# A change to a kernel

A Trainium2 kernel in raw Bass. Each change is traced through the code before it is run; then its result is given, and at the end why.

## The inputs

The reference program's inputs, by name, type and shape:

~~~text
L0_attn_hidden_states: float32 [16, 256, 128]
L0_attn_Wq: float32 [128, 128]
L0_attn_bq: float32 [128]
L0_attn_Wk: float32 [128, 128]
L0_attn_bk: float32 [128]
L0_attn_Wv: float32 [128, 128]
L0_attn_bv: float32 [128]
L0_attn_Wfq: float32 [128, 128]
L0_attn_bfq: float32 [128]
L0_attn_Wfk: float32 [128, 128]
L0_attn_bfk: float32 [128]
L0_ffn_norm_scale: float32 [128]
L0_ffn_gate_w: float32 [32, 128]
L0_ffn_gate_b: float32 [32]
L0_ffn_w1: float32 [32, 256, 128]
L0_ffn_b1: float32 [32, 256]
L0_ffn_w2: float32 [32, 128, 128]
L0_ffn_b2: float32 [32, 128]
~~~

## The kernel

This version passes the check below. Parts that the changes do not touch are left out, as marked.

~~~python
from contextlib import ExitStack
import concourse.bass as bass
from concourse import mybir
P = 128
H = 128
NTOK = 4096
NTILE = NTOK // P
NCHUNK = 2
CT = NTILE // NCHUNK
NE = 32
TOPK = 4
PAIRS = CT * TOPK
GT = 4
EW = 3 * H
ST = -(-(CT * TOPK + NE - 1) // (2 * GT)) * 2 * GT
NG = ST // GT
GW = GT * H
SLOTS = ST * P
NB = CT // 2
NHEAD = 16
HD = H // NHEAD
EPS = 1e-5
LIMIT = 7.0
NPHASE = 2 * NCHUNK
NRG = CT // GT
CG = 4
NCG = CT // CG
KVW = H + NHEAD
NGF = NCHUNK * NG
COMB_A = NGF - CT
COMB_B = 2
CTB = CT * 5 // 8
STORE_LAG = 5
ALU = mybir.AluOpType
ACT = mybir.ActivationFunctionType
F32 = mybir.dt.float32
BF16 = mybir.dt.bfloat16
I32 = mybir.dt.int32
U32 = mybir.dt.uint32
X_AXIS = mybir.AxisListType.X
def sweep(eng, lead, n, tail, body, cut=None, late=None, steps=2):
    for k in range(lead):
        body(k, k % 2, k // 2)
    for first, stop, run in ((lead, cut or n, body), (cut or n, n, late)):
        if first < stop:
            assert (stop - first) % steps == 0 and first % 2 == 0
            with eng.Fori(0, (stop - first) // steps) as i:
                for j in range(steps):
                    run(i * steps + (first + j), j % 2, i * (steps // 2) + (first + j) // 2)
    for k in range(n, n + tail):
        (late or body)(k, k % 2, k // 2)
def live(k, lag, n):
    return not isinstance(k, int) or 0 <= k - lag < n
def wait_count(eng, sem, count):
    if not isinstance(count, int) or count > 0:
        eng.wait_ge(sem, count)
def build(nc, x, wq, bq, wk, bk, wvT, bv, wfqT, bfq, wfkT, bfk,
          nscale, gwT, gate_b, w12T, b1, b2, out, xs, ys):
    with ExitStack() as ctx:
        def sb(name, shape, dt=F32):
            return ctx.enter_context(nc.sbuf_tensor(name, shape, dt))
        def sem(name):
            return ctx.enter_context(nc.semaphore(name))
        X = sb("X", [P, NTILE * H])
        U = sb("U", [P, NTILE * H])
        W = sb("W", [P, NE * EW])
        YG = sb("YG", [P, PAIRS, H])
# ... lines 68 to 78 left out
        before = sb("before", [P, P], BF16)
# ... lines 80 to 127 left out
        eid = sb("eid", [1, NCHUNK * ST], I32)
# ... lines 129 to 150 left out
        PS = ctx.enter_context(nc.psum_tensor("PS", [P, 8, 512], F32))
        TP = [PS[:, 0, :], PS[:, 1, :]]
        H1 = [PS[:, 2:4, :].rearrange("p a n -> p (a n)"), PS[:, 4:6, :].rearrange("p a n -> p (a n)")]
        HT = PS[:, 6, :]
        YP = PS[:, 7, :]
        LOG = [PS[:, 2, 0:GT * NE], PS[:, 5, 0:GT * NE]]
        RANK = PS[:, 3, :]
        CNT = PS[0:NE, 4, 0:1]
        SPAN = PS[0:NE, 4, 2:3]
        BASE = PS[:, 4, 4:4 + NE]
        EID = PS[0:1, 4, 64:64 + ST]
        KV = PS[:, 6, 0:H + 2]
        CTX = PS[:, 7, 0:2 * KVW].rearrange("p (a n) -> p a n", a=2)
# ... lines 164 to 180 left out
        base_done = sem("base_done")
# ... lines 182 to 185 left out
        b2_added = sem("b2_added")
# ... lines 187 to 248 left out
        ZW = PAIRS // 2 * H
        NZ = SLOTS * H // (P * ZW)
        assert NZ * P * ZW == SLOTS * H
        NROUTER, NB12, NATTN, NW = 3, 3 + TOPK, 7 + 3, 1
        NCONST = 20
        def w1_pair(k):
            return W[:, bass.ds(k * (2 * EW), 2 * EW)].rearrange("p (e n) -> p e n", n=EW)[:, :, 0:2 * H]
        block = ctx.enter_context(nc.Block())
        @block.sync
        def _(sp):
# ... lines 259 to 290 left out
            def experts(f):
                def load(c, k, r):
                    wait_count(sp, x_turned, k + (f * NGF + c * NG - 1))
                    sp.dma_start(xrow[:, r, :], xs_v[c][bass.ds(k, 1)].rearrange("g p n -> (g p) n"))\
                        .then_inc(xrow_loaded[r], 16)
                def store(c, k, r):
                    sp.wait_ge(yrow_ready, k + (f * NGF + c * NG + 1))
                    sp.dma_start(ys_v[c][bass.ds(k, 1)].rearrange("g p n -> (g p) n"), yrow[:, r, :])\
                        .then_inc(yrow_stored[r], 16)
                lead = STORE_LAG + 1
                for c in range(NCHUNK):
                    sp.wait_ge(scattered[c], 16 * PAIRS * (f + 1))
                    for k in range(lead):
                        load(c, k, k % 2)
                        if k >= STORE_LAG:
                            store(c, k - STORE_LAG, (k - STORE_LAG) % 2)
                        elif c:
                            store(c - 1, NG + k - STORE_LAG, (k - STORE_LAG) % 2)
                    with sp.Fori(0, (NG - lead) // 2) as i:
                        for r in range(2):
                            load(c, i * 2 + (lead + r), r)
                            store(c, i * 2 + (lead + r - STORE_LAG), (r + STORE_LAG) % 2)
                for k in range(NG - STORE_LAG, NG):
                    store(NCHUNK - 1, k, k % 2)
            for f in range(2):
                experts(f)
            for c in range(NCHUNK):
                for g in range(NCG):
                    sp.wait_ge(b2_added, NCHUNK * NRG + c * NRG + (g + 1) * CG // GT)
                    sp.wait_ge(combined, PAIRS * (NCHUNK + c) + CG * TOPK * (g + 1))
                    t = c * CT + g * CG
                    sp.dma_start(out_v[c * NCG + g], X[:, t * H:(t + CG) * H].rearrange("p (t h) -> p t h", h=H))\
                        .then_inc(out_stored, 16)
            sp.wait_ge(out_stored, 16 * NCHUNK * NCG)
        @block.gpsimd
        def _(pool):
            made = [0]
            def step(ins):
                made[0] += 1
                ins.then_inc(const_step, 1)
# ... lines 331 to 339 left out
            step(g.memset(ones[:], 1.0))
            step(g.iota(expert_no[:], [[1, NE]], base=0, channel_multiplier=0, allow_small_or_imprecise_dtypes=True))
            step(g.iota(slot_no[:], [[1, ST]], base=0, channel_multiplier=0, allow_small_or_imprecise_dtypes=True))
            step(g.iota(steps128[:], [[P, CT]], base=0, channel_multiplier=0, allow_small_or_imprecise_dtypes=True))
            pool.wait_ge(const_step, made[0])
            step(g.affine_select(out=ident[:], in_=ident[:], compare_op=ALU.not_equal, fill=1.0, base=0,
# ... lines 346 to 365 left out
            def rest():
                wait_count(pool, rested, rests[0])
                rests[0] += 1
                g.memset(spread[:], 0.0).then_inc(rested, 1)
# ... lines 370 to 386 left out
            def gather(ph):
                c = ph % NCHUNK
                for r in range(2):
                    pool.wait_ge(yrow_stored[r], 16 * (NG // 2) * (ph + 1))
                if ph == 0:
                    for d in range(NCHUNK):
# ... lines 393 to 411 left out
        def _(act):
            a = nc.scalar
            def normalise(n):
                act.wait_ge(var_ready, n + 1)
                a.activation(vq[:], vq[:], ACT.Sqrt).then_inc(std_ready, 1)
            def route(ph, n):
                c = ph % NCHUNK
                normalise(n)
                act.wait_ge(norm_ready, n + 1)
                if ph >= NCHUNK:
                    act.wait_ge(scattered[c], 16 * PAIRS * (ph // NCHUNK))
                def rows(first, stop):
                    for t in range(first, stop):
                        i = (c * CT + t) * H
                        a.activation(U[:, i:i + H], X[:, i:i + H], ACT.Identity, scale=rs[:, CT + t:CT + t + 1],
                                     bias=nshift[:, t:t + 1]).then_inc(u_done, 1)
                rows(0, GT + 2)
                if ph == 0:
                    act.wait_ge(router_loaded, 16 * NROUTER)
                for q in range(NRG):
                    Q = ph * NRG + q
                    act.wait_ge(uT_done, Q + 1)
                    wait_count(act, logits_done, Q - 1)
                    a.activation(tT[:, q % 2, :], TP[q % 2], ACT.Copy, scale=scale_col[:, 0:1]).then_inc(tT_done, 1)
                    if q == 0:
                        rows(GT + 2, CT // 2)
                act.wait_ge(res_ready, ph + 1)
                for t in range(CT):
                    xt = X[:, (c * CT + t) * H:(c * CT + t + 1) * H]
                    if t < CT // 2:
                        act.wait_ge(u_done, CT // 2 * ph + t + 1)
                    else:
                        act.wait_ge(u2_done, CT // 2 * (ph - 1) + t + 1)
                    a.activation(xt, xt, ACT.Identity, scale=bscale[:, t:t + 1], bias=bshift[:, t:t + 1])\
                        .then_inc(base_done, 1)
                act.wait_ge(dlog_ready, ph + 1)
                a.activation(elog[:], dlog[:], ACT.Exp).then_inc(elog_ready, 1)
            def experts(f):
                g0 = f * NGF
                def step(k, r, m):
                    s = 1 - r
                    if live(k, 0, NGF):
                        act.wait_ge(x_turned, k + (g0 + 1))
                        wait_count(act, h1_done, k + (g0 - 1))
                        a.activation(xT[:, r, :], TP[r], ACT.Copy, bias=1.0).then_inc(xT_ready, 1)
                    if live(k, 4, NGF):
                        act.wait_ge(y_done, k + (g0 - 3))
                        wait_count(act, yrow_stored[r], (m + (g0 // 2 - 2)) * 16)
                        a.activation(yrow[:, r, :], YP, ACT.Copy).then_inc(yrow_ready, 1)
                    if live(k, 3, NGF):
                        act.wait_ge(hid_turned, k + (g0 - 2))
                        wait_count(act, y_done, k + (g0 - 4))
                        a.activation(hidT[:, s, :], HT, ACT.Copy).then_inc(hidT_ready, 1)
                    if live(k, 1, NGF):
                        act.wait_ge(glu_ready, k + g0)
                        wait_count(act, hid_ready, k + (g0 - 2))
                        a.activation(swish[:, s, :], glu[:, s, :], ACT.Gelu_apprx_sigmoid).then_inc(swish_ready, 1)
                sweep(act, 8, NGF, 4, step, steps=4)
            def attention(c, n):
                n0 = c * NB
                normalise(n)
                act.wait_ge(norm_ready, n + 1)
                def norm_rows(k, s):
                    wait_count(act, a_turned, k + (n0 - 1))
                    for i in range(2):
                        t = k * 2 + i
                        a.activation(arow[:, s, i * H:(i + 1) * H], X[:, bass.ds((t + c * CT) * H, H)], ACT.Identity,
                                     scale=rs[:, bass.ds(t, 1)], bias=nshift[:, bass.ds(t, 1)]).then_inc(arow_ready, 1)
                def step(k, r, m):
                    s = 1 - r
                    if live(k, -1, NB):
                        norm_rows(k + 1, s)
                    if live(k, 0, NB):
                        act.wait_ge(a_turned, k + (n0 + 1))
                        wait_count(act, qkv_done, k + (n0 - 1))
                        a.activation(aT[:, r, :], PS[:, 0, 0:2 * H], ACT.Copy).then_inc(aT_ready, 1)
                    if live(k, 2, NB):
                        act.wait_ge(q_turned, k + (n0 - 1))
                        wait_count(act, ctx_done, k + (n0 - 3))
                        a.activation(qT[:, r, :], PS[:, 1, 0:2 * H], ACT.Copy).then_inc(qT_ready, 1)
                    if live(k, 1, NB):
                        act.wait_ge(nmax_ready, k + n0)
                        wait_count(act, kv_done, k + (n0 - 2))
                        for i in range(4):
                            a.activation(esm[:, s, i, :], PS[:, 2 + 2 * s + i // 2, (i % 2) * H:(i % 2 + 1) * H], ACT.Exp,
                                         bias=nmax[:, s, i:i + 1], accum_out=ssum[:, s, i:i + 1]).then_inc(esm_ready, 1)
                    if c == 0 and live(k, 1, NB):
                        act.wait_ge(srec_ready, k + n0)
                        for i in range(2):
                            a.activation(vext[:, s, i, 0:H], PS[:, 2 + 2 * s + i, 2 * H:3 * H], ACT.Copy,
                                         scale=vext[:, s, i, H:H + 1]).then_inc(v_copied, 1)
                norm_rows(0, 0)
                sweep(act, 4, NB - 2, 5, step)
            for c in range(NCHUNK):
                route(c, c)
            def shifted_w1(k, r, m):
                act.wait_ge(shift_done, k + 1)
                a.activation(w1_pair(k), PS[:, 2 + r, :].rearrange("p (e n) -> p e n", e=2), ACT.Copy).then_inc(w_ready, 1)
            sweep(act, 0, NE // 2, 0, shifted_w1)
            def add_b2(f):
                for n in range(f * NCHUNK * NRG, (f + 1) * NCHUNK * NRG):
                    act.wait_ge(b2_turned, n + 1)
                    wait_count(act, b2_done, n - 1)
                    a.activation(xT[:, n % 2, :], TP[n % 2], ACT.Copy).then_inc(b2_copied, 1)
            add_b2(0)
            experts(0)
            for c in range(NCHUNK):
                attention(c, NCHUNK + 2 * c)
                route(NCHUNK + c, NCHUNK + 2 * c + 1)
            experts(1)
            add_b2(1)
        @block.vector
        def _(dve):
            v = nc.vector
            linked = [0]
            def link(ins):
                linked[0] += 1
                ins.then_inc(chain, 1)
                dve.wait_ge(chain, linked[0])
            def stats(t, c):
                v.bn_stats(st[:, bass.ds(t * 6, 6)], X[:, bass.ds(t * H, H)]).then_inc(stats_done[c], 1)
            def normalise(c, done, n, rows):
                dve.wait_ge(stats_done[c], CT * done)
                s6 = st[:, c * CT * 6:(c + 1) * CT * 6].rearrange("p (t s) -> p s t", s=6)
                linked[0] += 2
                v.tensor_tensor(sum2[:], s6[:, 1, :], s6[:, 4, :], ALU.add).then_inc(chain, 1)
                v.tensor_tensor(dif[:], s6[:, 1, :], s6[:, 4, :], ALU.subtract).then_inc(chain, 1)
                link(v.tensor_tensor(var[:], s6[:, 2, :], s6[:, 5, :], ALU.add))
                link(v.scalar_tensor_tensor(dif[:], dif[:], 0.25, dif[:], ALU.mult, ALU.mult))
                link(v.scalar_tensor_tensor(var[:], var[:], 1.0 / H, dif[:], ALU.mult, ALU.add))
                link(v.tensor_scalar(vq[:, 0:CT], var[:], EPS, None, ALU.add))
                v.scalar_tensor_tensor(vq[:, CT:2 * CT], vq[:, 0:CT], EPS, var[:], ALU.mult, ALU.add)\
                    .then_inc(var_ready, 1)
                dve.wait_ge(std_ready, n + 1)
                link(v.reciprocal(rs[:], vq[:]))
                v.scalar_tensor_tensor(nshift[:], sum2[:], -0.5, rs[:, rows], ALU.mult, ALU.mult)\
                    .then_inc(norm_ready, 1)
            def route(ph, n, between=None):
                c = ph % NCHUNK
                normalise(c, 1 if ph < NCHUNK else 3, n, slice(CT, 2 * CT))
                link(v.tensor_scalar(bscale[:], rs[:, 0:CT], 0.5, 1.0, ALU.mult, ALU.add))
                v.scalar_tensor_tensor(bshift[:], sum2[:], -0.25, rs[:, 0:CT], ALU.mult, ALU.mult).then_inc(res_ready, 1)
# ... lines 554 to 566 left out
                for q in range(NRG):
                    Q = ph * NRG + q
# ... lines 569 to 602 left out
                def begins(first, stop):
                    link(v.tensor_tensor(where[:, first * NE:stop * NE].rearrange("p (t e) -> p t e", e=NE),
                                         RANK[:, first * NE:stop * NE].rearrange("p (t e) -> p t e", e=NE),
                                         base[:].rearrange("p (o e) -> p o e", o=1)
                                         .broadcast_to([P, stop - first, NE]), ALU.add))
                def slots(first, stop):
                    n = stop - first
                    pr = slice(first * TOPK, stop * TOPK)
                    ch = chosen[:, (c * CT + first) * TOPK * NE:(c * CT + stop) * TOPK * NE]
                    pl = place[:, first * TOPK * NE:stop * TOPK * NE]
                    link(v.tensor_tensor(pl.rearrange("p (t k e) -> p t k e", k=TOPK, e=NE),
                                         ch.rearrange("p (t k e) -> p t k e", k=TOPK, e=NE),
                                         where[:, first * NE:stop * NE].rearrange("p (t o e) -> p t o e", o=1, e=NE)
                                         .broadcast_to([P, n, TOPK, NE]), ALU.mult))
                    with nc.allow_low_precision(reason="one integer and zeros"):
                        link(v.tensor_reduce(pos[:, pr], pl.rearrange("p (t e) -> p t e", e=NE), X_AXIS, ALU.add))
                def slots_to_rows(first, stop):
                    pr = slice(first * TOPK, stop * TOPK)
                    link(v.tensor_scalar(pos_a[:, pr], pos[:, pr], P - 1, 2, ALU.bitwise_and, ALU.logical_shift_left))
                    link(v.tensor_scalar(pos_b[:, pr], pos[:, pr], 7, GT - 1, ALU.logical_shift_right, ALU.bitwise_and))
                    link(v.tensor_tensor(pos_a[:, pr], pos_a[:, pr], pos_b[:, pr], ALU.bitwise_or))
                    link(v.tensor_scalar(pos_b[:, pr], pos[:, pr], 9, 9, ALU.logical_shift_right, ALU.logical_shift_left))
                    v.tensor_tensor(row[:, c * PAIRS + first * TOPK:c * PAIRS + stop * TOPK], pos_a[:, pr], pos_b[:, pr],
                                    ALU.bitwise_or).then_inc(rows_ready, stop - first)
                def tile_experts():
                    dve.wait_ge(eid_done, ph + 1)
                    v.tensor_scalar(eid[:, c * ST:(c + 1) * ST], EID, float(NE - 1), float(EW), ALU.min, ALU.mult)\
                        .then_inc(route_done, 1)
                def end():
                    v.tensor_scalar(ended[:], slot_no[:], span[:, 0:1], None, ALU.is_ge).then_inc(ended_ready, 1)
                def rows(first, stop):
                    slots(first, stop)
                    slots_to_rows(first, stop)
# ... lines 636 to 646 left out
                def weights():
                    dve.wait_ge(elog_ready, ph + 1)
                    el = elog[:].rearrange("p (t k) -> p t k", k=TOPK)
                    link(v.tensor_reduce(esum[:], el, X_AXIS, ALU.add))
                    link(v.reciprocal(erec[:], esum[:]))
                    link(v.scalar_tensor_tensor(wtop[:, c * PAIRS:(c + 1) * PAIRS].rearrange("p (t k) -> p t k", k=TOPK),
                                                el, 0.5, erec[:].rearrange("p (t o) -> p t o", o=1).broadcast_to(tk),
                                                ALU.mult, ALU.mult))
                return slots, slots_to_rows, weights
            def split(src, rest, dst):
                link(v.tensor_copy(dst[:], src[:]))
                link(v.tensor_tensor(rest[:], src[:], dst[:], ALU.subtract))
                for q in (1, 2):
                    link(v.tensor_copy(dst[NE * q:NE * q + NE, :], rest[NE * q:NE * q + NE, :]))
                link(v.tensor_tensor(rest[64:96, :], rest[64:96, :], dst[64:96, :], ALU.subtract))
                v.tensor_copy(dst[64:96, :], rest[64:96, :]).then_inc(bias_ready, 1)
            class Combine:
                def __init__(self, t, r, m, c, f):
                    self.t, self.r, self.m, self.c, self.f, self.ph = t, r, m, c, f, f * NCHUNK + c
                def add(self, j):
                    t, base = self.t, PAIRS * self.ph
                    if j == 0:
                        dve.wait_ge(gathered[self.r], (self.m + (self.ph * CT // 2 + 1)) * (16 * TOPK))
                    else:
                        dve.wait_ge(combined, t * TOPK + (base + j))
                    xt = X[:, bass.ds(t * H + self.c * CT * H, H)]
                    v.scalar_tensor_tensor(xt, YG[:, bass.ds(t * TOPK + j, 1), :].rearrange("p o h -> p (o h)"),
                                           wtop[:, bass.ds(t * TOPK + (self.c * PAIRS + j), 1)], xt,
                                           ALU.mult, ALU.add).then_inc(combined, 1)
                def stats(self):
                    dve.wait_ge(combined, self.t * TOPK + (PAIRS * self.ph + TOPK))
                    stats(self.t + self.c * CT, self.c)
            def experts(f, beside=()):
                g0 = f * NGF
                def step(k, r, m, combining=False):
                    s = 1 - r
                    h1 = H1[s].rearrange("p (q g f) -> p g q f", q=GT, g=2)
                    adding = combining and live(k, COMB_A, CT)
                    tile = Combine(k - COMB_A, r, m - COMB_A // 2, 0, f)
                    def add(j):
                        if adding:
                            tile.add(j)
                    add(0)
                    if live(k, 1, NGF):
                        dve.wait_ge(h1_done, k + g0)
                        wait_count(dve, swish_ready, k + (g0 - 2))
                        v.tensor_scalar(glu[:, s, :].rearrange("p (q f) -> p q f", q=GT), h1[:, 0],
                                        LIMIT, None, ALU.min).then_inc(glu_ready, 1)
                    add(1)
                    if live(k, 1, NGF):
                        wait_count(dve, hid_ready, k + (g0 - 2))
                        v.tensor_scalar(lin[:, s, :].rearrange("p (q f) -> p q f", q=GT), h1[:, 1],
                                        -LIMIT, LIMIT, ALU.max, ALU.min).then_inc(lin_ready, 1)
                    add(2)
                    if live(k, 1, NGF):
                        dve.wait_ge(swish_ready, k + g0)
                        dve.wait_ge(lin_ready, k + g0)
                        wait_count(dve, hid_turned, k + (g0 - 2))
                        v.scalar_tensor_tensor(hid[:, s, :], lin[:, s, :], 1.0, swish[:, s, :], ALU.add, ALU.mult)\
                            .then_inc(hid_ready, 1)
                    add(3)
                    if isinstance(k, int) and 1 <= k <= len(beside):
                        beside[k - 1]()
                    if adding and f == 0:
                        tile.stats()
                if f == 0:
                    dve.wait_ge(b2_added, NCHUNK * NRG)
                dve.wait_ge(base_done, CT * (f * NCHUNK + 1))
                sweep(dve, 8, NGF, 2, step, COMB_A, lambda k, r, m: step(k, r, m, True), steps=4)
            def combine(ph, first, stop):
                c = ph % NCHUNK
                dve.wait_ge(b2_added, (ph + 1) * NRG)
                for t0 in range(first, stop, 2):
                    for r in range(2):
                        dve.wait_ge(gathered[r], 16 * TOPK * ((ph * CT + t0) // 2 + 1))
                    for k in range(TOPK):
                        for t in (t0, t0 + 1):
                            if k:
                                dve.wait_ge(combined, PAIRS * ph + TOPK * t0 + 2 * (k - 1) + t % 2 + 1)
                            xt = X[:, (c * CT + t) * H:(c * CT + t + 1) * H]
                            w = c * PAIRS + t * TOPK + k
                            v.scalar_tensor_tensor(xt, YG[:, t * TOPK + k, :], wtop[:, w:w + 1], xt,
                                                   ALU.mult, ALU.add).then_inc(combined, 1)
                    if ph < NCHUNK:
                        for t in (t0, t0 + 1):
                            dve.wait_ge(combined, PAIRS * ph + TOPK * (t0 + 2) - 2 + t % 2 + 1)
                            stats(c * CT + t, c)
            def attention(c, n, beside=None):
                n0 = c * NB
                normalise(c, 2, n, slice(0, CT))
                if beside:
                    beside()
                def step(k, r, m):
                    s = 1 - r
                    tile = Combine(k - COMB_B, r, m - COMB_B // 2, NCHUNK - 1, 0) if c == 0 else None
                    def add(j):
                        if tile and live(k, COMB_B, CTB):
                            tile.add(j)
                    if live(k, 1, NB):
                        dve.wait_ge(qkv_done, k + n0)
                        v.tensor_reduce(nmax[:, s, :].rearrange("p (a b) -> p a b", a=2),
                                        PS[:, 2 + 2 * s:4 + 2 * s, 0:2 * H].rearrange("p a (b h) -> p a b h", b=2),
                                        X_AXIS, ALU.max, negate=True).then_inc(nmax_ready, 1)
                    add(0)
                    if live(k, 3, NB):
                        dve.wait_ge(ctx_done, k + (n0 - 2))
                        v.reciprocal(drec[:], CTX[:, :, H:KVW]).then_inc(drec_ready, 1)
                        add(1)
                        dve.wait_ge(drec_ready, k + (n0 - 2))
                        v.tensor_tensor(ctxs[:].rearrange("p a (h d) -> p a h d", d=HD),
                                        CTX[:, :, 0:H].rearrange("p a (h d) -> p a h d", d=HD),
                                        drec[:].rearrange("p a (h o) -> p a h o", o=1).broadcast_to([P, 2, NHEAD, HD]),
                                        ALU.mult).then_inc(ctxs_ready, 1)
                        add(2)
                        dve.wait_ge(ctxs_ready, k + (n0 - 2))
                        xt = X[:, bass.ds((k - 3) * (2 * H) + c * CT * H, 2 * H)]
                        v.tensor_tensor(xt, xt, ctxs[:].rearrange("p a n -> p (a n)"), ALU.add).then_inc(attn_done, 1)
                    else:
                        add(1)
                        add(2)
                    if live(k, 1, NB):
                        dve.wait_ge(esm_ready, (k + n0) * 4)
                        wait_count(dve, kv_done, k + (n0 - 2))
                        v.reciprocal(vext[:, s, :, H:H + 1],
                                     ssum[:, s, :].rearrange("p (a b) -> p a b", b=2)[:, :, 1:2]).then_inc(srec_ready, 1)
                        if c:
                            dve.wait_ge(srec_ready, k + n0)
                            v.tensor_tensor(vext[:, s, :, 0:H], PS[:, 2 + 2 * s:4 + 2 * s, 2 * H:3 * H],
                                            vext[:, s, :, H:H + 1].broadcast_to([P, 2, H]), ALU.mult)\
                                .then_inc(v_copied, 2)
                    if live(k, 2, NB):
                        dve.wait_ge(kv_done, k + (n0 - 1))
                        wait_count(dve, ctx_done, k + (n0 - 3))
                        v.tensor_tensor(kvd[:, r, 0:H], KV[:, 0:H], headblock[:], ALU.mult).then_inc(kvd_ready, 1)
                        v.tensor_tensor(kvd[:, r, H:KVW], headcol[:], KV[:, H:H + 1].broadcast_to([P, NHEAD]),
                                        ALU.mult).then_inc(kvd_ready, 1)
                    add(3)
                    if live(k, 3, NB):
                        dve.wait_ge(attn_done, k + (n0 - 2))
                        for i in range(2):
                            stats((k - 3) * 2 + (i + c * CT), c)
                    if tile and live(k, COMB_B, CTB):
                        tile.stats()
                sweep(dve, 4, NB, 4, step, steps=4)
                dve.wait_ge(attn_done, n0 + NB)
# ... lines 792 to 796 left out
            for c in range(NCHUNK):
# ... lines 798 to 807 left out
                if c == 0:
                    dve.wait_ge(b_loaded, 16 * NB12)
                    split(b1_f, b1_r, b1_p)
                    link(v.tensor_tensor(centre[:], centre[:], ident[:], ALU.add))
                    v.tensor_scalar(centre[:], centre[:], scale_col[:, 0:1], None, ALU.mult).then_inc(centre_ready, 1)
            dve.wait_ge(fold_done, 1)
            dve.wait_ge(attn_loaded, 16 * NATTN)
# ... lines 815 to 818 left out
            def add_b2(f):
                first, stop = f * NCHUNK * NRG, (f + 1) * NCHUNK * NRG
                def weigh(n):
                    t = n % (NCHUNK * NRG) * GT * TOPK
                    if n >= NRG:
                        dve.wait_ge(b2_turned, n - NRG + 1)
                    v.tensor_tensor(place[:, n % NRG * GW:(n % NRG + 1) * GW].rearrange("p (t e) -> p t e", e=NE),
                                    chosen[:, t * NE:(t + GT * TOPK) * NE].rearrange("p (t e) -> p t e", e=NE),
                                    wtop[:, t:t + GT * TOPK].rearrange("p (t o) -> p t o", o=1)
                                    .broadcast_to([P, GT * TOPK, NE]), ALU.mult).then_inc(weighted, 1)
                dve.wait_ge(base_done, CT * NCHUNK * (f + 1))
                weigh(first)
                weigh(first + 1)
                for n in range(first, stop):
                    if n + 2 < stop:
                        weigh(n + 2)
                    dve.wait_ge(b2_done, n + 1)
                    g = n - first
                    xt = X[:, g * GW:(g + 1) * GW]
                    v.tensor_tensor(xt, xt, PS[:, 4 + n % 2, :], ALU.add).then_inc(b2_added, 1)
            add_b2(0)
            experts(0)
            attention(0, NCHUNK)
            slots_a, rows_a, weights_a = route(NCHUNK, NCHUNK + 1, lambda: combine(NCHUNK - 1, CTB, CTB + 2))
            combine(NCHUNK - 1, CTB + 2, CT)
            attention(1, NCHUNK + 2, lambda: (slots_a(GT, CT), rows_a(GT, CT), weights_a()))
            slots_b, rows_b, weights_b = route(NCHUNK + 1, NCHUNK + 3)
            experts(1, [lambda: slots_b(GT, 2 * GT), lambda: slots_b(2 * GT, 3 * GT), lambda: slots_b(3 * GT, CT),
                        lambda: rows_b(GT, CT), weights_b])
            add_b2(1)
            combine(NPHASE - 1, 0, CT)
        @block.tensor
        def _(pe):
            te = nc.tensor
            def turn(dst, src, n):
                for q in range(n):
                    last = te.transpose(dst[:, q * P:(q + 1) * P], src[:, q * H:(q + 1) * H], ident[:])
                return last
            def route(ph):
                c = ph % NCHUNK
                def turned(q):
                    if q < NRG // 2:
                        pe.wait_ge(u_done, CT // 2 * ph + (q + 1) * GT)
                    else:
                        pe.wait_ge(u2_done, CT // 2 * (ph - 1) + (q + 1) * GT)
                    wait_count(pe, tT_done, ph * NRG + q - 1)
                    t0 = (c * CT + q * GT) * H
                    turn(TP[q % 2], U[:, t0:t0 + GW], GT).then_inc(uT_done, 1)
                def scores(q):
                    pe.wait_ge(tT_done, ph * NRG + q + 1)
                    if ph == q == 0:
                        pe.wait_ge(bias_ready, 1)
                    wait_count(pe, topi_done, (ph * NRG + q - 1) * GT)
                    te.matmul(LOG[q % 2].rearrange("p (t e) -> p t e", e=NE), parts_on[:],
                              gb_p[:].rearrange("p (o e) -> p o e", o=1).broadcast_to([96, GT, NE]), start=True, stop=False)
                    for i in range(GT):
                        last = te.matmul(LOG[q % 2][:, i * NE:(i + 1) * NE], tT[:, q % 2, i * P:(i + 1) * P], gw[:],
                                         start=False, stop=(i == GT - 1))
                    last.then_inc(logits_done, 1)
                def rank(q):
                    pe.wait_ge(mask_ready, ph * NRG + q + 1)
                    if q == 0:
                        wait_count(pe, route_done, ph)
                    for i in range(q * GT, (q + 1) * GT):
                        m = mask[:, i * NE:(i + 1) * NE]
                        n = CT - 1 - i
                        te.matmul(RANK[:, i * NE:(i + 1) * NE], before[:], m, start=(i == 0), stop=(i in (0, CT - 1)))
                        if n:
                            te.matmul(RANK[:, (i + 1) * NE:CT * NE].rearrange("p (t e) -> p t e", e=NE), ones[:],
                                      m.rearrange("p (o e) -> p o e", o=1).broadcast_to([P, n, NE]),
                                      start=(i == 0), stop=False)
                        last = te.matmul(CNT, m, ones[:, 0:1], start=(i == 0), stop=(i == CT - 1))
                    return last
                turned(0)
                for q in range(NRG):
                    if q + 1 < NRG:
                        turned(q + 1)
                    scores(q)
                    if q >= 2:
                        rank(q - 2)
                rank(NRG - 2)
                rank(NRG - 1).then_inc(counted, 1)
                pe.wait_ge(ntiles_ready, ph + 1)
                te.matmul(SPAN, ends[:], ntiles[:], start=True, stop=True)
                te.matmul(BASE, ntiles[:, 0:1].broadcast_to([NE, P]), starts128[:], start=True, stop=True)\
                    .then_inc(spans_done, 1)
                pe.wait_ge(ended_ready, ph + 1)
                pe.wait_ge(based, 2 * ph + 2)
                te.matmul(EID, ones[0:NE, 0:1], ended[:], start=True, stop=True).then_inc(eid_done, 1)
            def experts(f):
                g0 = f * NGF
                def experts_of(g):
                    _, es = nc.values_load_multi_w_load_instructions(
                        eid[0:1, bass.ds(g * GT, GT)], engines=[te.engine], min_val=0, max_val=(NE - 1) * EW,
                        skip_runtime_bounds_check_because="the router cuts them to NE - 1 times EW")
                    return es
                def step(k, r, m):
                    s = 1 - r
                    if live(k, 0, NGF):
                        pe.wait_ge(xrow_loaded[r], (m + (g0 // 2 + 1)) * 16)
                        wait_count(pe, xT_ready, k + (g0 - 1))
                        turn(TP[r], xrow[:, r, :], GT).then_inc(x_turned, 1)
                    if live(k, 3, NGF):
                        pe.wait_ge(hid_ready, k + (g0 - 2))
                        wait_count(pe, hidT_ready, k + (g0 - 3))
                        turn(HT, hid[:, s, :], GT).then_inc(hid_turned, 1)
                    if live(k, 1, NGF):
                        es = experts_of(k - 1)
                        pe.wait_ge(xT_ready, k + g0)
                        wait_count(pe, glu_ready, k + (g0 - 2))
                        wait_count(pe, lin_ready, k + (g0 - 2))
                        for q in range(GT):
                            h1 = H1[s][:, q * 2 * H:(q + 1) * 2 * H]
                            last = te.matmul(h1, xT[:, s, q * P:(q + 1) * P], W[:, bass.ds(es[q], 2 * H)],
                                             start=True, stop=True)
                        last.then_inc(h1_done, 1)
                    if live(k, 3, NGF):
                        es = experts_of(k - 3)
                        pe.wait_ge(hidT_ready, k + (g0 - 2))
                        wait_count(pe, yrow_ready, k + (g0 - 3))
                        for q in range(GT):
                            y = YP[:, q * H:(q + 1) * H]
                            last = te.matmul(y, hidT[:, s, q * P:(q + 1) * P], W[:, bass.ds(es[q] + 2 * H, H)],
                                             start=True, stop=True)
                        last.then_inc(y_done, 1)
                sweep(pe, 8, NGF, 3, step, steps=8)
            def attention(c):
                n0 = c * NB
                def step(k, r, m):
                    s = 1 - r
                    if live(k, 1, NB):
                        pe.wait_ge(aT_ready, k + n0)
                        wait_count(pe, v_copied, (k + (n0 - 2)) * 2)
                        for i in range(2):
                            o = PS[:, 2 + 2 * s + i, 0:3 * H]
                            te.matmul(o, parts_on[:], abias_p[:], start=True, stop=False)
                            last = te.matmul(o, aT[:, s, i * P:(i + 1) * P], qkvW[:], start=False, stop=True)
                        last.then_inc(qkv_done, 1)
                    if live(k, 0, NB):
                        pe.wait_ge(arow_ready, (k + (n0 + 1)) * 2)
                        wait_count(pe, aT_ready, k + n0)
                        turn(PS[:, 0, :], arow[:, r, :], 2).then_inc(a_turned, 1)
                    if live(k, 2, NB):
                        pe.wait_ge(esm_ready, (k + (n0 - 1)) * 4)
                        wait_count(pe, qT_ready, k + (n0 - 2))
                        for i in range(2):
                            last = te.transpose(PS[:, 1, i * P:(i + 1) * P], esm[:, r, 2 * i, :], ident[:])
                        last.then_inc(q_turned, 1)
                    if live(k, 3, NB):
                        pe.wait_ge(kvd_ready, (k + (n0 - 2)) * 2)
                        pe.wait_ge(qT_ready, k + (n0 - 2))
                        wait_count(pe, attn_done, k + (n0 - 3))
                        for i in range(2):
                            last = te.matmul(CTX[:, i, :], qT[:, s, i * P:(i + 1) * P], kvd[:, s, :],
                                             start=True, stop=True)
                        last.then_inc(ctx_done, 1)
                    if live(k, 2, NB):
                        pe.wait_ge(v_copied, (k + (n0 - 1)) * 2)
                        wait_count(pe, kvd_ready, (k + (n0 - 2)) * 2)
                        for i in range(2):
                            last = te.matmul(KV, esm[:, r, 2 * i + 1, :], vext[:, r, i, :], start=(i == 0), stop=(i == 1))
                        last.then_inc(kv_done, 1)
                sweep(pe, 4, NB, 3, step, steps=4)
# ... lines 982 to 993 left out
            def add_b2(f):
                first, stop = f * NCHUNK * NRG, (f + 1) * NCHUNK * NRG
                def turned(n):
                    pe.wait_ge(weighted, n + 1)
                    wait_count(pe, b2_copied, n - 1)
                    turn(TP[n % 2], place[:, n % NRG * GW:(n % NRG + 1) * GW], GT).then_inc(b2_turned, 1)
                turned(first)
                for n in range(first, stop):
                    if n + 1 < stop:
                        turned(n + 1)
                    pe.wait_ge(b2_copied, n + 1)
                    wait_count(pe, b2_added, n - 1)
                    for i in range(GT):
                        last = te.matmul(PS[:, 4 + n % 2, i * H:(i + 1) * H], xT[:, n % 2, i * P:(i + 1) * P], b2_s[:],
                                         start=True, stop=True)
                    last.then_inc(b2_done, 1)
            pe.wait_ge(w_loaded, 16 * NW)
            pe.wait_ge(b1_spread, 16 * 3)
            pe.wait_ge(centre_ready, 1)
            def shift(k, r, m):
                wait_count(pe, w_ready, k - 1)
                o = PS[:, 2 + r, :].rearrange("p (e n) -> p e n", e=2)
                te.matmul(o, centre[:], w1_pair(k), start=True, stop=False)
                te.matmul(o, overH[:], b1_3[:, bass.ds(k * (4 * H), 4 * H)].rearrange("p (e n) -> p e n", e=2),
                          start=False, stop=True)\
                    .then_inc(shift_done, 1)
            sweep(pe, 2, NE // 2, 0, shift)
            pe.wait_ge(w_ready, NE // 2)
            pe.wait_ge(b_loaded, 16 * NB12)
            add_b2(0)
            pe.wait_ge(fold_copied, 2)
            for f in range(2):
                pe.wait_ge(route_done, (f + 1) * NCHUNK)
                if f == 0:
                    pe.wait_ge(b2_added, NCHUNK * NRG)
                experts(f)
                pe.wait_ge(yrow_ready, (f + 1) * NGF)
                if f == 1:
                    add_b2(1)
                if f == 0:
                    pe.wait_ge(bias_ready, 3)
                    for c in range(NCHUNK):
                        if c:
                            pe.wait_ge(route_done, NCHUNK + c)
                        attention(c)
                        route(NCHUNK + c)
def kernel(L0_attn_hidden_states, L0_attn_Wq, L0_attn_bq, L0_attn_Wk, L0_attn_bk, L0_attn_Wv, L0_attn_bv,
           L0_attn_Wfq, L0_attn_bfq, L0_attn_Wfk, L0_attn_bfk, L0_ffn_norm_scale, L0_ffn_gate_w, L0_ffn_gate_b,
           L0_ffn_w1, L0_ffn_b1, L0_ffn_w2, L0_ffn_b2):
    import numpy as np
    import concourse.bacc as bacc
    from concourse.bass_utils import run_bass_kernel_spmd
    arr = {n: np.asarray(a) for n, a in (
# ... lines 1047 to 1051 left out
    laid = [
# ... lines 1053 to 1057 left out
        ("w12T", np.concatenate([w1.transpose(3, 0, 2, 1).reshape(H, NE, 2 * H), arr["w2"].transpose(2, 0, 1)],
                                axis=2).reshape(H, NE * EW)),
        ("b1", arr["b1"].reshape(NE, H, 2).transpose(0, 2, 1).reshape(NE, 2 * H)), ("b2", arr["b2"]),
    ]
    nc = bacc.Bacc("TRN2", target_bir_lowering=False, num_devices=1)
    arrays, args = {}, []
    for name, a in laid:
        a = np.ascontiguousarray(a)
        arrays["in_" + name] = a
        args.append(nc.dram_tensor("in_" + name, a.shape, mybir.dt.from_np(a.dtype), kind="ExternalInput").ap())
    out = nc.dram_tensor("out", (NTOK, H), F32, kind="ExternalOutput").ap()
    xs = [nc.dram_tensor(f"xs{c}", (SLOTS, H), F32, kind="Internal").ap() for c in range(NCHUNK)]
    ys = [nc.dram_tensor(f"ys{c}", (SLOTS, H), F32, kind="Internal").ap() for c in range(NCHUNK)]
# ... lines 1071 to 1074 left out
~~~

## The check

Each version is built for the chip and then run in the instruction-level simulator with its race detector on. The run must end, and the outputs must be finite and agree with the reference within bounds. A version can fail by a data race, a semaphore race, a deadlock, NaN or inf, wrong values, a read of memory that it has not written, or a refusal by the build. The simulator fills memory that was never written with NaN and refuses most reads of bytes that still belong to an earlier tile.

## Change 1, to the kernel above

~~~diff
--- before.py
+++ after.py
@@ -27,7 +27,8 @@
 NCG = CT // CG
 KVW = H + NHEAD
 NGF = NCHUNK * NG
-COMB_A = NGF - CT
+COMB_A = 1
+CTA = NG // 2
 COMB_B = 2
 CTB = CT * 5 // 8
 STORE_LAG = 5
@@ -304,14 +305,12 @@
                         load(c, k, k % 2)
                         if k >= STORE_LAG:
                             store(c, k - STORE_LAG, (k - STORE_LAG) % 2)
-                        elif c:
-                            store(c - 1, NG + k - STORE_LAG, (k - STORE_LAG) % 2)
                     with sp.Fori(0, (NG - lead) // 2) as i:
                         for r in range(2):
                             load(c, i * 2 + (lead + r), r)
                             store(c, i * 2 + (lead + r - STORE_LAG), (r + STORE_LAG) % 2)
-                for k in range(NG - STORE_LAG, NG):
-                    store(NCHUNK - 1, k, k % 2)
+                    for k in range(NG - STORE_LAG, NG):
+                        store(c, k, k % 2)
             for f in range(2):
                 experts(f)
             for c in range(NCHUNK):
@@ -446,27 +445,27 @@
                         .then_inc(base_done, 1)
                 act.wait_ge(dlog_ready, ph + 1)
                 a.activation(elog[:], dlog[:], ACT.Exp).then_inc(elog_ready, 1)
-            def experts(f):
-                g0 = f * NGF
+            def experts(f, c):
+                g0 = f * NGF + c * NG
                 def step(k, r, m):
                     s = 1 - r
-                    if live(k, 0, NGF):
+                    if live(k, 0, NG):
                         act.wait_ge(x_turned, k + (g0 + 1))
                         wait_count(act, h1_done, k + (g0 - 1))
                         a.activation(xT[:, r, :], TP[r], ACT.Copy, bias=1.0).then_inc(xT_ready, 1)
-                    if live(k, 4, NGF):
+                    if live(k, 4, NG):
                         act.wait_ge(y_done, k + (g0 - 3))
                         wait_count(act, yrow_stored[r], (m + (g0 // 2 - 2)) * 16)
                         a.activation(yrow[:, r, :], YP, ACT.Copy).then_inc(yrow_ready, 1)
-                    if live(k, 3, NGF):
+                    if live(k, 3, NG):
                         act.wait_ge(hid_turned, k + (g0 - 2))
                         wait_count(act, y_done, k + (g0 - 4))
                         a.activation(hidT[:, s, :], HT, ACT.Copy).then_inc(hidT_ready, 1)
-                    if live(k, 1, NGF):
+                    if live(k, 1, NG):
                         act.wait_ge(glu_ready, k + g0)
                         wait_count(act, hid_ready, k + (g0 - 2))
                         a.activation(swish[:, s, :], glu[:, s, :], ACT.Gelu_apprx_sigmoid).then_inc(swish_ready, 1)
-                sweep(act, 8, NGF, 4, step, steps=4)
+                sweep(act, 8, NG, 4, step, steps=4)
             def attention(c, n):
                 n0 = c * NB
                 normalise(n)
@@ -514,11 +513,13 @@
                     wait_count(act, b2_done, n - 1)
                     a.activation(xT[:, n % 2, :], TP[n % 2], ACT.Copy).then_inc(b2_copied, 1)
             add_b2(0)
-            experts(0)
+            for c in range(NCHUNK):
+                experts(0, c)
             for c in range(NCHUNK):
                 attention(c, NCHUNK + 2 * c)
                 route(NCHUNK + c, NCHUNK + 2 * c + 1)
-            experts(1)
+            for c in range(NCHUNK):
+                experts(1, c)
             add_b2(1)
         @block.vector
         def _(dve):
@@ -676,29 +677,27 @@
                 def stats(self):
                     dve.wait_ge(combined, self.t * TOPK + (PAIRS * self.ph + TOPK))
                     stats(self.t + self.c * CT, self.c)
-            def experts(f, beside=()):
-                g0 = f * NGF
-                def step(k, r, m, combining=False):
+            def experts(f, c, beside=()):
+                g0 = f * NGF + c * NG
+                def step(k, r, adding=None):
                     s = 1 - r
                     h1 = H1[s].rearrange("p (q g f) -> p g q f", q=GT, g=2)
-                    adding = combining and live(k, COMB_A, CT)
-                    tile = Combine(k - COMB_A, r, m - COMB_A // 2, 0, f)
                     def add(j):
                         if adding:
-                            tile.add(j)
+                            adding.add(j)
                     add(0)
-                    if live(k, 1, NGF):
+                    if live(k, 1, NG):
                         dve.wait_ge(h1_done, k + g0)
                         wait_count(dve, swish_ready, k + (g0 - 2))
                         v.tensor_scalar(glu[:, s, :].rearrange("p (q f) -> p q f", q=GT), h1[:, 0],
                                         LIMIT, None, ALU.min).then_inc(glu_ready, 1)
                     add(1)
-                    if live(k, 1, NGF):
+                    if live(k, 1, NG):
                         wait_count(dve, hid_ready, k + (g0 - 2))
                         v.tensor_scalar(lin[:, s, :].rearrange("p (q f) -> p q f", q=GT), h1[:, 1],
                                         -LIMIT, LIMIT, ALU.max, ALU.min).then_inc(lin_ready, 1)
                     add(2)
-                    if live(k, 1, NGF):
+                    if live(k, 1, NG):
                         dve.wait_ge(swish_ready, k + g0)
                         dve.wait_ge(lin_ready, k + g0)
                         wait_count(dve, hid_turned, k + (g0 - 2))
@@ -708,11 +707,24 @@
                     if isinstance(k, int) and 1 <= k <= len(beside):
                         beside[k - 1]()
                     if adding and f == 0:
-                        tile.stats()
-                if f == 0:
-                    dve.wait_ge(b2_added, NCHUNK * NRG)
-                dve.wait_ge(base_done, CT * (f * NCHUNK + 1))
-                sweep(dve, 8, NGF, 2, step, COMB_A, lambda k, r, m: step(k, r, m, True), steps=4)
+                        adding.stats()
+                def beside_of(n, t, m):
+                    if c == 0 or n % 2 == 0:
+                        return None
+                    return Combine(t, (n - COMB_A) // 2 % 2, m, 0, f)
+                if c == 0:
+                    if f == 0:
+                        dve.wait_ge(b2_added, NCHUNK * NRG)
+                    dve.wait_ge(base_done, CT * (f * NCHUNK + 1))
+                lead = 8 if beside else 4
+                for k in range(lead):
+                    step(k, k % 2, beside_of(k, (k - COMB_A) // 2, (k - COMB_A) // 4))
+                with dve.Fori(0, (NG - lead) // 4) as i:
+                    for j in range(4):
+                        n = lead + j
+                        step(i * 4 + n, n % 2, beside_of(n, i * 2 + (n - COMB_A) // 2, i + (n - COMB_A) // 4))
+                for k in range(NG, NG + 2):
+                    step(k, k % 2)
             def combine(ph, first, stop):
                 c = ph % NCHUNK
                 dve.wait_ge(b2_added, (ph + 1) * NRG)
@@ -837,15 +849,19 @@
                     xt = X[:, g * GW:(g + 1) * GW]
                     v.tensor_tensor(xt, xt, PS[:, 4 + n % 2, :], ALU.add).then_inc(b2_added, 1)
             add_b2(0)
-            experts(0)
+            experts(0, 0)
+            experts(0, 1)
+            combine(0, CTA, CT)
             attention(0, NCHUNK)
             slots_a, rows_a, weights_a = route(NCHUNK, NCHUNK + 1, lambda: combine(NCHUNK - 1, CTB, CTB + 2))
             combine(NCHUNK - 1, CTB + 2, CT)
             attention(1, NCHUNK + 2, lambda: (slots_a(GT, CT), rows_a(GT, CT), weights_a()))
             slots_b, rows_b, weights_b = route(NCHUNK + 1, NCHUNK + 3)
-            experts(1, [lambda: slots_b(GT, 2 * GT), lambda: slots_b(2 * GT, 3 * GT), lambda: slots_b(3 * GT, CT),
-                        lambda: rows_b(GT, CT), weights_b])
+            experts(1, 0, [lambda: slots_b(GT, 2 * GT), lambda: slots_b(2 * GT, 3 * GT), lambda: slots_b(3 * GT, CT),
+                           lambda: rows_b(GT, CT), weights_b])
+            experts(1, 1)
             add_b2(1)
+            combine(NCHUNK, CTA, CT)
             combine(NPHASE - 1, 0, CT)
         @block.tensor
         def _(pe):
@@ -905,24 +921,24 @@
                 pe.wait_ge(ended_ready, ph + 1)
                 pe.wait_ge(based, 2 * ph + 2)
                 te.matmul(EID, ones[0:NE, 0:1], ended[:], start=True, stop=True).then_inc(eid_done, 1)
-            def experts(f):
-                g0 = f * NGF
+            def experts(f, c):
+                g0 = f * NGF + c * NG
                 def experts_of(g):
                     _, es = nc.values_load_multi_w_load_instructions(
-                        eid[0:1, bass.ds(g * GT, GT)], engines=[te.engine], min_val=0, max_val=(NE - 1) * EW,
+                        eid[0:1, bass.ds(g * GT + c * ST, GT)], engines=[te.engine], min_val=0, max_val=(NE - 1) * EW,
                         skip_runtime_bounds_check_because="the router cuts them to NE - 1 times EW")
                     return es
                 def step(k, r, m):
                     s = 1 - r
-                    if live(k, 0, NGF):
+                    if live(k, 0, NG):
                         pe.wait_ge(xrow_loaded[r], (m + (g0 // 2 + 1)) * 16)
                         wait_count(pe, xT_ready, k + (g0 - 1))
                         turn(TP[r], xrow[:, r, :], GT).then_inc(x_turned, 1)
-                    if live(k, 3, NGF):
+                    if live(k, 3, NG):
                         pe.wait_ge(hid_ready, k + (g0 - 2))
                         wait_count(pe, hidT_ready, k + (g0 - 3))
                         turn(HT, hid[:, s, :], GT).then_inc(hid_turned, 1)
-                    if live(k, 1, NGF):
+                    if live(k, 1, NG):
                         es = experts_of(k - 1)
                         pe.wait_ge(xT_ready, k + g0)
                         wait_count(pe, glu_ready, k + (g0 - 2))
@@ -932,7 +948,7 @@
                             last = te.matmul(h1, xT[:, s, q * P:(q + 1) * P], W[:, bass.ds(es[q], 2 * H)],
                                              start=True, stop=True)
                         last.then_inc(h1_done, 1)
-                    if live(k, 3, NGF):
+                    if live(k, 3, NG):
                         es = experts_of(k - 3)
                         pe.wait_ge(hidT_ready, k + (g0 - 2))
                         wait_count(pe, yrow_ready, k + (g0 - 3))
@@ -941,7 +957,7 @@
                             last = te.matmul(y, hidT[:, s, q * P:(q + 1) * P], W[:, bass.ds(es[q] + 2 * H, H)],
                                              start=True, stop=True)
                         last.then_inc(y_done, 1)
-                sweep(pe, 8, NGF, 3, step, steps=8)
+                sweep(pe, 8, NG, 3, step, steps=8)
             def attention(c):
                 n0 = c * NB
                 def step(k, r, m):
@@ -1026,7 +1042,8 @@
                 pe.wait_ge(route_done, (f + 1) * NCHUNK)
                 if f == 0:
                     pe.wait_ge(b2_added, NCHUNK * NRG)
-                experts(f)
+                for c in range(NCHUNK):
+                    experts(f, c)
                 pe.wait_ge(yrow_ready, (f + 1) * NGF)
                 if f == 1:
                     add_b2(1)
~~~

### Trace

1. Hunks in order.
- Constants: `COMB_A` goes from 32 to 1, and `CTA = NG // 2` is new.
- SP `experts`: the five late stores of each chunk move in front of the next chunk's loads (`xrow`, `yrow`, `ys`).
- ACT `experts(f, c)`: base `g0 = f * NGF + c * NG`, bounds `NG`, sweep of 8, `NG`, 4.
- ACT driver: two calls per `f`.
- DVE `experts(f, c, beside)`: own loops, with a `Combine` object on odd steps of chunk 1.
- DVE driver: split calls, plus `combine(0, CTA, CT)` and `combine(NCHUNK, CTA, CT)`.
- PE `experts(f, c)`: new base, `eid` offset `c * ST`, sweep of 8, `NG`, 3, steps 8.
- PE driver: a loop over `c`.

2. Constants. CT = 16, PAIRS = 64. ST = ceil(95/8)*8 = 96, so NG = 24, NGF = 48, CTA = 12, NRG = 4. In `sweep`, 24 - 8 = 16 divides by 4 (ACT) and by 8 (PE). The DVE loops cover 24 - 4 = 20 or 24 - 8 = 16, both divisible by 4. The SP loop has (24 - 6)//2 = 9 trips. No group is lost.

3. SP order. Chunk 0 loads 0..5 and stores 0, then the loop loads 6..23 and stores 1..18, then the tail stores 19..23. Could the tail block for ever? Store 23 waits `yrow_ready` 24, made by ACT step 27 after `y_done` 24, which PE makes in step 26. PE step 26 needs `hid_ready` 24 (DVE step 24) and `yrow_ready` 23 (ACT step 26). None needs a chunk 1 load. ACT step 27 also waits `yrow_stored[1]` >= (13 - 2)*16 = 176, which is eleven odd stores, groups 1..21, all issued earlier. The tail drains.

4. SP chunk 1. Load 0 waits `x_turned` >= 23, so group 22, the last user of `xrow` slot 0, has been turned. Load 1 waits 24. PE step 0 waits `xrow_loaded[0]` >= (0 + 12 + 1)*16 = 208, the thirteenth even load. Can two DMAs on one such semaphore be in flight together? The load two groups later requires the earlier group's turn, which waited for its full count. For `yrow_stored`, ACT writes the slot again only after its preceding store completed. Each wait has one set of increments.

5. Pipeline refill on PE, ACT and DVE at g0 = 24.
- PE k = 0 writes TP[0] after `xT_ready` 23.
- ACT k = 0 writes xT slot 0 after `h1_done` 23.
- PE k = 1 writes H1[0] after `glu_ready` and `lin_ready` 23, the reads of group 22.
- DVE k = 1 writes `glu` slot 0 after `swish_ready` 23, and `hid` after `hid_turned` 23.
- PE k = 3 writes HT after `hidT_ready` 24 and YP after `yrow_ready` 24.
- ACT k = 3 writes hidT slot 0 after `y_done` 23; k = 4 writes yrow slot 0 after `yrow_stored[0]` >= (2 + 12 - 2)*16 = 192.

NG is even, so slots keep their parity. A middle trip, PE k = 12, waits `xT_ready` 36 for local group 11, which is global group 35. The last, k = 26, uses group 23 and waits `hidT_ready` 48. PSUM banks are therefore released exactly as their next writer needs.

6. Expert numbers. `g * GT + c * ST` at c = 1 starts at 96, and the last group gives 92 + 96 = 188 with width 4, ending at 192 = NCHUNK * ST. `route_done` >= (f+1)*2 precedes both calls. In bounds and written.

7. DVE tile indices. With c = 1 and no `beside`, lead = 4: k = 1 gives t = 0, k = 3 gives t = 1. In the loop n = 5 gives t = 2i + 2, r = 0, m = i + 1; n = 7 gives t = 2i + 3, r = 1, m = i + 1. At i = 4 these are tiles 10 and 11, m = 5. So 0..11 are done, once each. The `gathered` target is 64*(m+1) for f = 0, equal to the tile's ordinal in its parity; for f = 1 eight more per parity and phase are added by `self.ph * CT // 2`. Could an even step pass a bad object? `beside_of` returns None there, and k = 24, 25 pass none.

8. Does DVE stopping at chunk 1 step 1 for `gathered[0]` >= 64 close a cycle? Pool waits `yrow_stored[r]` >= 16*12, which is chunk 0's twelve stores per parity. Step 3 shows these come before chunk 1's loads. Under the old order the last stores were mixed with chunk 1 loads. The rest of `gather` is left out; its pacing between tiles sharing a parity semaphore cannot be traced. The printed entry condition needs nothing of DVE beyond chunk 0.

9. Remaining tiles, f = 0. `combine(0, 12, 16)` waits `gathered[r]` >= 64*7 then 64*8, matching tiles 12..15. `combined` stands at 48; for t0 = 12, k = 1 the waits are 49 and 50, as produced. It ends at 64, which is the base of phase 1's `Combine`. Statistics: 12 from `stats` in the steps and 4 from `combine` with ph < 2 give 16, so `stats_done[0]` reaches 32 for `normalise(c, 2, ...)`. `gather(1)` reusing YG would need phase 0's reads, and those all precede `attention` in the DVE queue.

10. f = 1. Tiles 0..11 of phase 2 go into X in `experts(1, 1)`, after `base_done` 48 was waited for at c = 0. Then `add_b2(1)` adds to X region by region, and `combine(2, 12, 16)` waits `b2_added` >= 12, covering tiles 12..15. Does `add_b2` touch tile 11 before its last add lands? That region waits `b2_done` for n = first + 2, hence `weighted` of a DVE instruction queued after tile 11's add. The Trainium skill's VectorE page warns that a same-engine read after write needs a semaphore or an intervening instruction; here a completed later DVE instruction, seen through PE, stands between, and the queue is strict FIFO.

11. Does delaying tiles 12..15 past `add_b2(1)` block anything? `add_b2` waits `base_done`, `b2_turned` and `b2_done`, none tied to gathers of phase 3. A gather still held for `combined` behind `add_b2(1)` is freed by `combine(2, ...)`, which of gathers waits only on those of phase 2. SP's output of chunk 0, region 3, waits `combined` 192 and `b2_added` 12, which together come after its last writes to X.

12. `beside` at f = 1, c = 0: five callbacks at k = 1..5, lead = 8, so all are integer steps. `rows_b` runs at k = 4, and SP wants `scattered[1]` only after chunk 0. Weights for phase 2 come from `weights_a`, before these tiles. `weights_b` precedes `add_b2(1)`. No starvation.

13. Weighing: counts, slots and bounds agree at both chunk seams. The riskiest new access is the early read of YG at chunk 1 step 1, closed by `dve.wait_ge(gathered[self.r], ...)`. The doubt left is the unseen gather pacing, now consumed earlier. The forecast is that the version passes.

Verdict before the run: it passes the check (chance of passing: 86 in 100).

### Result

The version passed the check. It also gave the right result on a Trainium2 chip.

## Why change 1 passed

A near version deadlocked:

~~~text
DeadlockException: Deadlock detected!
simulate(): machine quiescent with 6 timeline(s) still parked — deadlock:
  The program has branches, so an instruction said to be still to come may never run.
  Core 0: PL is stuck at I-2175 (RegisterMove, just before kernel.py:381): rows_ready (Sem141) is 52 and must be >= 56. Everything found on this core that adds to it has run; DVE I-5885 (TensorTensor, kernel.py:626) is the last in program order.
[cut]
~~~

From that version to this one:

~~~diff
--- before.py
+++ after.py
@@ -717,5 +717,5 @@
                         dve.wait_ge(b2_added, NCHUNK * NRG)
                     dve.wait_ge(base_done, CT * (f * NCHUNK + 1))
-                lead = 4
+                lead = 8 if beside else 4
                 for k in range(lead):
                     step(k, k % 2, beside_of(k, (k - COMB_A) // 2, (k - COMB_A) // 4))
~~~

The easiest place to break is the set of router callbacks run inside the new DVE loops. `if isinstance(k, int) and 1 <= k <= len(beside):` runs callback k - 1 only when k is a Python integer. `experts(1, 0, ...)` passes five callbacks, needing integer steps 1 to 5. Here `lead = 8 if beside else 4` gives integer steps 0 to 7; the remaining 16 groups make four trips of four. The two closing steps are 24 and 25, above five.

The near version has `lead = 4`. Only the three `slots_b` callbacks run. At steps 4 and 5 k is a loop expression, so `rows_b(GT, CT)` and `weights_b` are never emitted, and no error is raised at build.

The message fits. `.then_inc(rows_ready, stop - first)` adds 16 in each of four phases, 64 in all. The missing `rows_b(GT, CT)` is worth 12, leaving 52, and Pool needs 56. The message says everything found that adds to `rows_ready` has run. Pool's waiting line is not printed. The other five parked timelines likely follow from it: SP waits for `scattered[1]`, which Pool's remaining scatters must raise.

The rule comes from the code and the message. The missing `weights_b` would be a second fault there: not run. The passing version has neither fault.

The trace in hindsight. The forecast was right. Step 12 decided it: "five callbacks at k = 1..5, lead = 8, so all are integer steps", with `rows_b` at k = 4. That is the line whose loss deadlocked the near version, though step 13 named the early read of `YG` as the riskiest access instead.

Steps 8 and 13 left the pacing of `gather` open because its lines are left out; the simulator pass settles that for the simulated run, and the separate correct chip run shows a right result on the chip. Steps 8, 9 and 11 touch left-out gather lines.

To carry over. When a loop is split or its unrolled lead shortened, check that every callback gated on `isinstance(k, int)` still falls in an integer step, and count the semaphore increments that a skipped callback would take away.
